# A change to a kernel

A Trainium2 kernel in raw Bass. Each change is traced through the code before it is run; then its result is given, and at the end why.

## The inputs

From the reference program:

~~~python
kernel_name = 'mk_gnn_preln_d2_gnn_r8_1e8d78'
~~~

The reference program's inputs, by name, type and shape:

~~~text
x: float32 [3750, 256]
src: int32 [120000]
dst: int32 [120000]
edge_type_8: int32 [120000]
L0_gnn_conv_weights: float32 [8, 4, 256, 64]
L0_gnn_attn_l: float32 [8, 4, 64]
L0_gnn_attn_r: float32 [8, 4, 64]
L0_gnn_h_bias: float32 [256]
L1_gnn_basis: float32 [4, 256, 256]
L1_gnn_comp: float32 [8, 4]
L1_gnn_loop_w: float32 [256, 256]
L1_gnn_h_bias: float32 [256]
L1_gnn_ln_gamma: float32 [256]
L1_gnn_ln_beta: float32 [256]
~~~

## The kernel

This version passes the check below. Parts that the changes do not touch are left out, as marked.

~~~python
from contextlib import ExitStack
import concourse.bass as bass
import numpy as np
from concourse import mybir
N, E, D, NREL, NH, HD = 3750, 120000, 256, 8, 4, 64
NB = 30
TAIL = N - (NB - 1) * 128
PAIRS = (E + NB * 255) // 256
CH = 2 * PAIRS
G = 32
KT = -(-CH // 128)
PAD = KT * 128 - CH
GROUPS = [(PAD, G - PAD)] + [(k, G) for k in range(G, KT * 128, G)]
SLOTS = E // 128 + NB
TWOS = (SLOTS - NB) // 2 * 2
# ... lines 16 to 23 stand in the diff
ROW0 = D + NH
WIDE = NREL * (ROW0 + NH)
CW = 424
FAR = 1048576.0
NEG = -1e30
CUT = 1e31
BIG = float(2.0**100)
F32, I32, BF16, FR = mybir.dt.float32, mybir.dt.int32, mybir.dt.bfloat16, mybir.dt.float32r
U8 = mybir.dt.uint8
UPPER = -4096
ND = 5
CUTS = 15
SIGNS = 21
TURN = 22
ALU = mybir.AluOpType
ACT = mybir.ActivationFunctionType
AX = mybir.AxisListType.X
VE, SE, SYE = mybir.EngineType.DVE, mybir.EngineType.Activation, mybir.EngineType.SP
def program(nc, x, src, dst, et, w0, al, ar, hb0, basis, comp, loopw, hb1, gam, bet, out):
    tab0 = nc.dram_tensor("tab0", [NB * 128 * NREL, ROW0], F32).ap()
    tab1 = nc.dram_tensor("tab1", [NB * 128 * NREL, D], F32).ap()
    bytes0, bytes1 = (t.rearrange("(o r) f -> o (r f)", o=1).bitcast(U8) for t in (tab0, tab1))
    w1d = [nc.dram_tensor(f"w1d{i}", [128, 2, 2304], F32).ap() for i in range(2)]
    sdst = nc.dram_tensor("sdst", [EP, 1], F32).ap()
    skey = nc.dram_tensor("skey", [EP, 1], F32).ap()
    okey = nc.dram_tensor("okey", [E], F32).ap()
    place = nc.dram_tensor("place", [N, 1], F32).ap()
    dlt = nc.dram_tensor("dlt", [KT * 128, 128], BF16).ap()
    typ = nc.dram_tensor("typ", [KT * 128, 128], BF16).ap()
    qd = nc.dram_tensor("qd", [KT * 128, 127], F32).ap()
    maskd = nc.dram_tensor("maskd", [6, KT, 4, 4, G], F32).ap()
    rtot = nc.dram_tensor("rtot", [ER], F32).ap()
    ctx = ExitStack()
    with ctx:
        def sb(name, shape, dt=F32):
            return ctx.enter_context(nc.sbuf_tensor(name, shape, dt))
        def sem(name):
            return ctx.enter_context(nc.semaphore(name))
        def over(name, shape, dt, at):
            return nc.alloc_sbuf_tensor_at(name, shape, dt, offset=at)[tuple(slice(None) for _ in shape)]
        X = sb("X", [128, NB, D])
        acc_at = nc.sbuf_base
        ACC = sb("ACC", [128, NB * ROW0])
        zx_at = nc.sbuf_base
        ZX = sb("ZX", [128, (2 * G + 2) * ROW0 + 4])[:, 4:(2 * G + 2) * ROW0 + 4]
        z_at = zx_at + 4 * ROW0 + 16
        Z = ZX[:, ROW0:(2 * G + 1) * ROW0]
        FE = Z.rearrange("p (s k f) -> p s k f", s=2, f=ROW0)
        STF = Z[:, 0:2 * NREL * ROW0].rearrange("p (s n) -> p s n", s=2)
        ST = [Z[:, a:a + 2 * NREL * ROW0].rearrange("p (s r f) -> p s r f", s=2, f=ROW0) for a in (0, G * ROW0)]
        z0 = 2 * NREL * ROW0
        W0 = Z[:, z0:z0 + 4096].rearrange("p (c n) -> p c n", c=2)
        BAS = Z[:, z0 + 4096:z0 + 6144].rearrange("p (c b o) -> p c b o", c=2, b=4)
        PRD = Z[:, z0 + 6144:z0 + 8192]
        oh_at = nc.sbuf_base
        OHZ = sb("OHZ", [128, 2 * G * 128])
        OH = OHZ.rearrange("p (s k d) -> p s k d", s=2, d=128)
        ERB = ACC[:, 6656:6656 + NB * 32]
        DLB = OHZ[:, G * 128:].bitcast(BF16).rearrange("p (s k e) -> p s k e", s=2, e=128)
        ALR = (OHZ[:, 4800:6848], Z[:, z0 + 4096:z0 + 6144])
        DN, SN, TN, KN, JN = (OHZ[0:ER, EC * i:EC * (i + 1)] for i in range(5))
        TK = OHZ[:, 4800:5824].rearrange("p (t e) -> p t e", e=128)
        TL = OHZ[:, 5824:6848].rearrange("p (t e) -> p t e", e=128)
        H = OHZ[:, 6848:7360].rearrange("p (s f) -> p s f", s=2)
        H1 = OHZ[:, 6144:6912].rearrange("p (s f) -> p s f", s=3)
        MR = OHZ[0:48, 7360:7872].rearrange("p (g h k) -> p g h k", g=4, h=4)
# ... lines 90 to 100 left out
        before, ident, after = IDX[:, 0:128], IDX[:, 1:129], IDX[:, 2:130]
# ... lines 102 to 304 left out
        s_nmean, s_sq, s_sg, s_first = (sem(f"s_{n}") for n in ("nmean", "sq", "sg", "first"))
# ... lines 306 to 323 left out
        d_fe = [[sem(f"d_fe{i}{j}") for j in range(4)] for i in range(2)]
        d_wj = [sem(f"d_wj{j}") for j in range(4)]
        d_out = sem("d_out")
        d_q = [sem(f"d_q{i}") for i in range(6)]
        d_r = [sem(f"d_r{i}") for i in range(4)]
        s_rk, d_rows = sem("s_rk"), sem("d_rows")
        NG = len(GROUPS)
        full = (NB - 1) * 128
        XS = ((0, 2), (2, 6), (6, 14), (14, 22), (22, NB - 1))
        NORMS = [(0, 2), (2, 6)] + [(a, a + 3) for a in range(6, NB, 3)]
        NPAIR = CH // 2
        NUNIT = len(UNITS)
        FIN = 11
        def x_of(k):
            return next((i for i, (a, b) in enumerate(XS) if k < b), len(XS))
        def norm_of(b):
            return next(i for i, (a, c) in enumerate(NORMS) if b < c) + 1
        def hx_of(layer, b, i):
            return HXA[:, i, b, :] if layer == 0 and b < ND else HX[layer][:, i, b % 2, :]
        def product_no(layer, b, j):
            if layer == 0 and b < ND:
                return 4 * b + j + 1 if j < 4 else 4 * ND + b + 1
            return 5 * b + j + 1 if layer == 0 else 5 * NB + 4 * b + j + 1
        def last_product(layer, b):
            return product_no(layer, b, 4 if layer == 0 else 3)
        def h_of(layer, b):
            return H[:, b % 2, :] if layer == 0 else H1[:, b % 3, :]
        def reuses_hx(layer, b):
            return b > 1 and (layer == 1 or b >= ND + 2)
        def pair_no(g, q):
            return (GROUPS[g][0] - PAD) // 2 + q
        def units_before(k):
            return sum(a < k for a, n in UNITS)
        def units_of(g):
            k0, n = GROUPS1[g]
            return range(units_before(k0), units_before(k0 + n))
        def quarters(g):
            return -(-GROUPS[g][1] // 8)
        def batch_no(g, c):
            return sum(quarters(i) for i in range(g)) + c // 8
        def halves(g):
            return 2 if GROUPS[g][1] > 4 else 1
        def scored(g, half):
            return sum(halves(i) for i in range(g)) + half + 1
        def all_scored(g):
            return scored(g, halves(g) - 1)
        def mask_loads(g):
            return 1 if GROUPS[g][1] == G else 4
        def added_in_turn(g):
            return 0 if GROUPS[g][1] <= 8 else 9 if g == NG - 1 else 4
        def cuts(g):
            return (6, 10, 14) if g == NG - 1 else (5, 8, 11)
        def fetched(g):
            return GROUPS[g][1] - (direct0(g) is not None)
        def landed(layer, g, k):
            if layer == 0:
                return d_fe[g % 2][0], sum(16 * fetched(i) for i in range(g % 2, g + 1, 2))
            before = sum(16 * fetched(i) for i in range(g % 2, NG, 2)) if k == 0 else 0
            return d_fe[g % 2][k], before + sum(16 * (part(i, c) == k) for i in range(g % 2, g + 1, 2) for c in range(GROUPS1[i][1])
                                               if not direct(GROUPS1[i][0] + c))
        def part(g, c):
            return c // 4 if g == len(GROUPS1) - 1 else c // 8
        def direct(k):
            return k in BY_SP or k in BY_ACT
        def place_of(k):
            by = BY_SP if k in BY_SP else BY_ACT
# ... lines 390 to 398 stand in the diff
        def direct_sem(g):
            return d_r[g % 4]
        def direct_uses(g):
            return sum(direct0(i) is not None for i in range(g % 4, g + 1, 4))
        def row_loads0(e, engine, g, first, last):
            k = direct0(g)
            c = GROUPS[g][0] + k
            if g >= 4 and first == 0:
                e.wait_ge(s_pair, pair_no(g - 4, k // 2) + 1)
            for p in range(first, last, 16):
                at = nc.values_load_multi_w_load_instructions(
                    ROWKEY0[c % 128:c % 128 + 1, c // 128 * 128 + p:c // 128 * 128 + p + 16], engines=[engine],
                    min_val=0, max_val=4 * ROW0 * (NB * 128 * NREL - 1), skip_runtime_bounds_check_because=
                    "a key is 8 times a node plus a type, or one of the padding's below 30000, times the bytes of a row")[1]
                for r, v in enumerate(at):
                    e.dma_start(rows0(g)[p + r:p + r + 1, k, :].bitcast(U8), bytes0[:, bass.ds(v, 4 * ROW0)]).then_inc(direct_sem(g), 16)
        def unit_of(k):
            return next(u for u, (a, n) in enumerate(UNITS) if a <= k < a + n)
        def rows_of(g, k):
            c = GROUPS1[g][0] + k
            return QROWS[place_of(c)[0]][:, :] if direct(c) else FE[:, g % 2, k, 0:D]
        def row_loads(e, engine, by, i, first, last):
            c = by[i]
            slot, use = place_of(c)
            if i >= 3 and first == 0:
                e.wait_ge(s_pair, NPAIR + unit_of(by[i - 3]) + 1)
            for p in range(first, last, 16):
                at = nc.values_load_multi_w_load_instructions(
                    ROWKEY[c % 128:c % 128 + 1, c // 128 * 128 + p:c // 128 * 128 + p + 16], engines=[engine],
                    min_val=0, max_val=4 * D * (NB * 128 * NREL - 1), skip_runtime_bounds_check_because=
                    "a key is 8 times a node plus a type, or one of the padding's below 30000, times the bytes of a row")[1]
                for r, v in enumerate(at):
                    e.dma_start(QROWS[slot][p + r:p + r + 1, :].bitcast(U8), bytes1[:, bass.ds(v, 4 * D)]).then_inc(d_q[slot], 16)
        def alone(b):
            return b % 5 in (0, 2)
        def so_far(b, kind):
            return sum(alone(k) == kind for k in range(b + 1))
        class Order:
            def __init__(self, own):
                self.own, self.count, self.past = own, {}, []
            def of(self, s=None):
                s = s or self.own
                self.count[s.num] = n = self.count.get(s.num, 0) + 1
                self.past = [(s, n), *self.past[:1]]
                return s, 1
            def last(self, k=1):
                return self.past[k - 1]
        def head_rows(n):
            return (lambda t: t.rearrange("p (h k) -> p h k", h=4),
                    lambda t: t.rearrange("p (h k) -> p h k", h=4)[:, :, 0],
                    lambda t: t.rearrange("p (h k) -> p h k", h=4)[:, :, n - 1])
        diag = FW, BW, MX, ZR
        cgv, g0, m0, fz, fe, fm = (g4[:, i, :] for i in range(6))
        rings = (6, 7, 1, 0), (6, 7, 1, 2, 3)
        def bank(p):
            return PB[rings[0][p % 4] if p < NPAIR else rings[1][(p - NPAIR) % 5]]
        def features(t, j):
            return t[:, 2 * ROW0 * j:2 * ROW0 * (j + 1)].rearrange("p (r f) -> p r f", f=ROW0)[:, :, 0:D]
        def two(t):
            return t.rearrange("p (r f) -> p r f", f=D)
        def heads(t):
            return t[:, :, 0:NREL * ROW0].rearrange("p c (r f) -> p c r f", f=ROW0)[:, :, :, D:ROW0]
        def stores(layer, b):
            return 16 * (NB // 2 * layer + b // 2 + 2 * layer * (b % 2))
        def by_chunk(t):
# ... lines 464 to 467 left out
        def _(sp):
# ... lines 469 to 502 left out
            for layer in range(2):
                to = (tab0, tab1)[layer].rearrange("(b p r) f -> b p r f", p=128, r=NREL)
                for b in range(NB):
# ... lines 506 to 518 left out
                    if b == NB - 1:
                        sp.wait_ge(s_e0, i + 1)
                        first, second = ((0, 3), (3, 6)) if layer == 0 else ((0, 4), (4, 6))
                        for k, rel in ((1, first), (3 - layer, second)):
# ... lines 523 to 543 left out
                            sp.dma_start(okey.rearrange("(p c) -> p c", c=EC)[p, :], KN[p, :]).then_inc(d_key, 16)
                        sp.wait_ge(s_key, 3)
                        for p in PARTS:
                            sp.dma_start(sdst[0:E, 0].rearrange("(p c) -> p c", c=EC)[p, :], JN[p, :]).then_inc(d_key, 16)
                    if layer == 0 and b == ND + 2:
                        sp.wait_ge(s_pad, 2)
                        sp.dma_start(skey[E:EP, 0].rearrange("(p c) -> p c", p=1), SN[0:1, 0:128]).then_inc(d_key, 16)
                        sp.dma_start(sdst[E:EP, 0].rearrange("(p c) -> p c", p=1), SN[0:1, 128:256]).then_inc(d_key, 16)
                    if layer == 0 and b == TURN:
                        sp.wait_ge(s_loc, 2)
                        sp.dma_start(dlt.rearrange("(t p) e -> p t e", p=128), TLB[:, :, :]).then_inc(d_dlt, 16)
                        sp.wait_ge(s_loc, 3)
                        sp.dma_start(typ.rearrange("(t p) e -> p t e", p=128), TYB[:, :, :]).then_inc(d_typ, 16)
                if layer == 1:
                    break
                sp.wait_ge(s_m, 2)
                sp.dma_start(qd.rearrange("(t p) e -> p t e", p=128), TK[:, :, 0:127]).then_inc(d_qd, 16)
                sp.wait_ge(s_mr, 1)
                sp.dma_start(maskd.rearrange("i t g h k -> (i t) (g h k)"), OHZ[0:48, 7360:7872]).then_inc(d_mk, 16)
                def load_targets(g):
                    k0, n = GROUPS[g]
                    sp.dma_start(DLB[:, g % 2, 0:n, :].rearrange("p k e -> p (k e)"),
                                 dlt[k0:k0 + n, :].rearrange("(o k) e -> o (k e)", o=1).to_broadcast([128, n * 128])
                                 ).then_inc(d_dlb[g % 2], 16)
                def load_types(g):
                    k0, n = GROUPS[g]
                    a = -(-n // 8)
                    sp.dma_start(TY[0:32 * a, g % 2, 0:128 * n // a],
                                 typ[k0:k0 + n, :].rearrange("(a k) e -> a (k e)", a=a).unsqueeze(1).to_broadcast([a, 32, 128 * n // a])
                                 ).then_inc(d_ty[g % 2], 16)
                def load_masks(g):
                    k0, n = GROUPS[g]
                    w = 4 // mask_loads(g)
                    for h in range(0, 4, w):
                        sp.dma_start(MK[:, :, n * h:n * h + n * w],
                                     maskd[:, k0 // 128, k0 % 128 // G, h:h + w, k0 % G:k0 % G + n].rearrange("(o i) h k -> o i (h k)", o=1)).then_inc(d_gm, 16)
                def load_steps(g):
                    k0, n = GROUPS[g]
                    sp.dma_start(QQ[0:4 * n, 1:128],
                                 qd[k0:k0 + n, :].unsqueeze(0).to_broadcast([4, n, 127])).then_inc(d_gq, 16)
                sp.wait_ge(d_dlt, 16)
                sp.wait_ge(s_er, 1)
                load_targets(0)
                sp.wait_ge(d_typ, 16)
                load_types(0)
                sp.wait_ge(d_mk, 16)
                load_masks(0)
                sp.wait_ge(d_qd, 16)
                load_steps(0)
                load_targets(1)
                load_types(1)
                sp.wait_ge(s_mm, 5 * NB)
                sp.wait_ge(s_ev, 3 * NB)
                sp.wait_ge(d_el, 16 * ND)
                sp.wait_ge(d_w1, 64)
                for i in range(2):
                    sp.wait_ge(d_tab[i], 16 * (NB // 2 + 2 * i))
                sp.wait_ge(s_w1p, 2)
                for g in range(NG):
                    if g + 1 < NG:
                        sp.wait_ge(s_z, g + 1)
                        load_masks(g + 1)
                        sp.wait_ge(s_mx, g + 1)
                        load_steps(g + 1)
                    if g + 2 < NG:
                        sp.wait_ge(s_sc, all_scored(g))
# ... lines 610 to 619 stand in the diff
                sp.wait_ge(d_w1, 64)
                sp.wait_ge(d_lws, 32)
                sp.wait_ge(s_pair, pair_no(NG - 2, G // 4))
                sp.dma_start(WX[1].bitcast(F32), w1d[1][:, :, 0:2048]).then_inc(d_wj[1], 16)
                sp.wait_ge(s_pair, pair_no(NG - 1, 0))
                sp.dma_start(WH[1].bitcast(F32), w1d[0][:, :, 0:2048]).then_inc(d_wj[0], 16)
            for i in range(2):
                sp.wait_ge(d_tab[i], 16 * (NB + 4 * i))
            sp.wait_ge(s_rk, 1)
            sp.wait_ge(s_sc, all_scored(NG - 1))
            for i in range(len(BY_SP)):
                row_loads(sp, SYE, BY_SP, i, 0, 128)
            for b in range(4, NB - 1, 5):
                sp.wait_ge(s_ap, so_far(b, True))
                sp.wait_ge(s_pl, so_far(b, False))
                sp.dma_start(out[(b - 4) * 128:(b + 1) * 128, :].rearrange("(b p) f -> p b f", p=128),
                             X[:, b - 4:b + 1, :]).then_inc(d_out, 16)
            sp.wait_ge(s_ap, so_far(NB - 1, True))
            sp.wait_ge(s_pl, so_far(NB - 3, False))
            sp.dma_start(out[25 * 128:28 * 128, :].rearrange("(b p) f -> p b f", p=128), X[:, 25:28, :]).then_inc(d_out, 16)
            sp.wait_ge(s_pl, so_far(NB - 1, False))
            sp.dma_start(out[28 * 128:full, :], X[:, NB - 2, :]).then_inc(d_out, 16)
            sp.dma_start(out[full:N, :], X[0:TAIL, NB - 1, :]).then_inc(d_out, 16)
            sp.wait_ge(d_out, 8 * 16)
        @block.gpsimd
        def _(pool):
            o = Order(o_pool)
            pool.memset(IDX[:, :], 0.0).then_inc(*o.of())
            pool.memset(MX[:, :], 0.0).then_inc(*o.of())
            pool.memset(ZR[:, :], 0.0).then_inc(*o.of())
            pool.memset(ones[:, :], 1.0).then_inc(*o.of())
            pool.memset(zer[:, :], 0.0).then_inc(*o.of())
            pool.memset(QQ[:, :], 0.0).then_inc(*o.of())
            pool.memset(sp4[:, :], 0.0).then_inc(*o.of())
            pool.memset(cnp[:, :], 0.0).then_inc(*o.of())
            pool.iota(iob[:, :], [[1, 128]], base=0, channel_multiplier=0,
                      allow_small_or_imprecise_dtypes=True).then_inc(*o.of())
            pool.iota(io30[:, :], [[1, NB]], base=0, channel_multiplier=0,
                      allow_small_or_imprecise_dtypes=True).then_inc(*o.of())
            pool.iota(key16[:, :], [[32, 4], [1, 4]], base=0, channel_multiplier=0,
                      allow_small_or_imprecise_dtypes=True).then_inc(*o.of())
            pool.iota(kid[:, :], [[128, KT]], base=0, channel_multiplier=1,
                      allow_small_or_imprecise_dtypes=True).then_inc(*o.of())
            pool.wait_ge(*o.last())
            pool.affine_select(out=ident[:, :], in_=ident[:, :], compare_op=ALU.not_equal, fill=1.0,
                               base=0, pattern=[[-1, 128]], channel_multiplier=1).then_inc(*o.of(s_const))
            pool.affine_select(out=MX[:, :], in_=MX[:, :], compare_op=ALU.not_equal, fill=1.0,
                               base=-127, pattern=[[-1, 128]], channel_multiplier=1).then_inc(*o.of())
            pool.affine_select(out=ZR[:, :], in_=ZR[:, :], compare_op=ALU.not_equal, fill=1.0,
                               base=127, pattern=[[-1, 128]], channel_multiplier=1).then_inc(*o.of(s_const))
            for j in range(4):
                pool.wait_ge(d_w[j], 16)
            pool.dma_start(cmp_[:, :], comp.rearrange("(o r) b -> o (r b)", o=1).to_broadcast([128, 32])).then_inc(d_m, 16)
            pool.wait_ge(s_zero, 2)
            pool.dma_start(nxi[0:ER - 1, :], dst[EC:E].rearrange("(p c) -> p c", c=EC)[:, 0:1]).then_inc(d_e[2], 16)
            pool.wait_ge(s_wx, 8)
            for c in range(2):
                pool.wait_ge(d_a[c], 16)
            for i in range(8):
                a, c, u = i // 4, i // 2 % 2, i % 2
                n = slice(1024 * u, 1024 * u + 1024)
                if i > 1:
                    pool.wait_ge(s_fr, i - 1)
                pool.tensor_tensor(PRD[:, n], W0[:, c, n], ALR[a][:, n], ALU.mult).then_inc(*o.of(s_fm))
            pool.wait_ge(d_b, 32)
            pool.wait_ge(d_m, 16)
            pool.wait_ge(s_wh, 8)
            pool.wait_ge(s_fr, 8)
            def relation_weights(c, relations):
                for r in relations:
                    w = (PRD, W0[:, 0, :])[c][:, 256 * r:256 * r + 256]
                    pool.tensor_scalar(w, BAS[:, c, 0, :], cmp_[:, 4 * r:4 * r + 1], None, ALU.mult).then_inc(*o.of())
                    for b in range(1, 4):
                        pool.wait_ge(*o.last())
                        pool.tensor_scalar(MT[:, 512:768], BAS[:, c, b, :], cmp_[:, 4 * r + b:4 * r + b + 1],
                                           None, ALU.mult).then_inc(*o.of())
                        pool.wait_ge(*o.last())
                        pool.tensor_tensor(w, w, MT[:, 512:768], ALU.add).then_inc(
                            *o.of(s_w1p if r == NREL - 1 and b == 3 else None))
            relation_weights(0, range(NREL))
            relation_weights(1, range(5))
            pool.wait_ge(s_flag, 1)
            pool.wait_ge(d_key, 8 * 16)
            pool.wait_ge(d_lws, 32)
            sort_if_needed(pool)
            pool.wait_ge(s_off, 1)
            for t in range(KT):
                at = bass.IndirectOffsetOnAxis(ap=offi[:, t:t + 1], axis=0)
                pool.indirect_dma_start(TD[:, t, :], None, sdst, at).then_inc(d_off, 16)
                pool.indirect_dma_start(TK[:, t, :], None, skey, at).then_inc(d_off, 16)
            pool.wait_ge(d_off, 16 * 2 * KT)
            pool.tensor_scalar(ROWKEY0[:, :].rearrange("p (t e) -> p t e", e=128), TK[:, :, :], 4.0 * ROW0, None, ALU.mult).then_inc(*o.of())
            pool.wait_ge(*o.last())
            relation_weights(1, range(5, NREL))
            def fetch(layer, g, tab, width):
# ... lines 715 to 722 stand in the diff
                    if (layer and direct(k0 + k)) or (layer == 0 and k == direct0(g)):
                        continue
                    at = bass.IndirectOffsetOnAxis(ap=KI[:, k0 + k:k0 + k + 1], axis=0)
                    to = FE[:, g % 2, k, 0:width] if layer else rows0(g)[:, k, :]
                    pool.indirect_dma_start(to, None, tab, at).then_inc(d_fe[g % 2][part(g, k) * layer], 16)
            pool.wait_ge(s_mm, 5 * NB)
            pool.wait_ge(s_ev, 3 * NB)
            pool.wait_ge(s_kt, KT)
            pool.wait_ge(d_el, 16 * ND)
            pool.wait_ge(d_w1, 64)
            for i in range(2):
                pool.wait_ge(d_tab[i], 16 * (NB // 2 + 2 * i))
            for g in range(NG):
                fetch(0, g, tab0, ROW0)
            pool.wait_ge(s_es, NG)
            for t in range(KT):
                at = bass.IndirectOffsetOnAxis(ap=offi1[:, t:t + 1], axis=0)
                pool.indirect_dma_start(TD[:, t, :], None, sdst, at).then_inc(d_off, 16)
                pool.indirect_dma_start(ERM[:, 128 * t:128 * t + 128], None, skey, at).then_inc(d_off, 16)
            pool.wait_ge(d_off, 16 * 4 * KT)
            pool.tensor_tensor(TD[:, :, :], TD[:, :, :], lo1[:, :].unsqueeze(2).to_broadcast([128, KT, 128]),
                               ALU.subtract).then_inc(*o.of(s_loc))
            pool.wait_ge(s_eg, NG)
            pool.tensor_scalar(ROWKEY[:, :], ERM[:, :], 4.0 * D, None, ALU.mult).then_inc(*o.of(s_rk))
            pool.wait_ge(s_kt, KT + 4)
            pool.tensor_copy(KI[:, :], TDF).then_inc(*o.of(s_loc))
            pool.wait_ge(s_mm, 9 * NB)
            pool.wait_ge(s_ev, 6 * NB)
            for i in range(2):
                pool.wait_ge(d_tab[i], 16 * (NB + 4 * i))
            pool.wait_ge(*o.last())
            for g in range(len(GROUPS1)):
                fetch(1, g, tab1, D)
            for b in range(NB):
                if not alone(b):
                    pool.wait_ge(s_first, so_far(b, False))
                    pool.tensor_tensor(X[:, b, :], X[:, b, :], ACC[:, ROW0 * b:ROW0 * b + D], ALU.add).then_inc(*o.of(s_pl))
        @block.vector
        def _(dv):
            o = Order(o_dve)
            dv.memset(X[:, NB - 1, :], 0.0).then_inc(*o.of(s_zero))
            dv.memset(nxi[:, :], 1 << 20).then_inc(*o.of(s_zero))
            dv.wait_ge(s_const, 1)
            dv.tensor_copy(idb[:, :], ident[:, :]).then_inc(*o.of())
            dv.tensor_copy(pid[:, 0:1], kid[:, 0:1]).then_inc(*o.of())
            dv.wait_ge(*o.last())
            dv.tensor_scalar(pid[:, 1:2], pid[:, 0:1], 28, 2, ALU.bitwise_and, ALU.logical_shift_right).then_inc(*o.of())
            dv.wait_ge(*o.last())
            dv.tensor_scalar(pid[:, 0:1], pid[:, 0:1], 99, None, ALU.bitwise_and).then_inc(*o.of())
            dv.wait_ge(*o.last())
            dv.tensor_copy(own[:, :], pid[:, :]).then_inc(*o.of())
            dv.wait_ge(*o.last())
            dv.tensor_scalar(pick[:, :], key16[:, :], own[:, 0:1], None, ALU.is_equal).then_inc(*o.of(s_pick))
            def norm_scale(a, b, no):
                dv.wait_ge(*o.last())
                dv.tensor_scalar(ve[:, a:b], mv[:, a:b, 1], 1e-5, None, ALU.add).then_inc(*o.of(s_ve))
                dv.wait_ge(s_sd, no)
                dv.reciprocal(rs[:, a:b], sd[:, a:b]).then_inc(*o.of())
                dv.wait_ge(*o.last())
                dv.scalar_tensor_tensor(nmr[:, a:b], mv[:, a:b, 0], -1.0, rs[:, a:b], ALU.mult,
                                        ALU.mult).then_inc(*o.of(s_nm))
            def first_stats(k):
                dv.wait_ge(d_x[x_of(k)], 16)
                dv.wait_ge(*o.last(2))
                dv.bn_stats(st6[:, k, :], X[:, k, :]).then_inc(*o.of())
# ... lines 788 to 1087 left out
            for b in range(NB):
# ... lines 1089 to 1105 left out
                elif b == ND - 1:
# ... lines 1107 to 1110 left out
                elif b > 3 and b + 5 < NB:
# ... lines 1112 to 1135 left out
            def load_places(g):
                k0, n = GROUPS[g]
                at = nc.values_load_multi_w_load_instructions(
                    b260[k0 // 128:k0 // 128 + 1, k0 % 128 // 2:(k0 % 128 + n) // 2], engines=[VE],
                    min_val=0, max_val=(NB - 1) * ROW0, skip_runtime_bounds_check_because=
                    "the number of the block is clamped to NB - 1 on the chip")[1]
# ... lines 1142 to 1180 left out
            def attend(g):
                k0, n = GROUPS[g]
                R, s = 4 * n, g % 2
                hk, first, final = head_rows(n)
# ... lines 1185 to 1188 left out
                if direct0(g) is not None:
# ... lines 1190 to 1196 left out
                dv.tensor_tensor(cgv, first(mf), sp4[:, :], ALU.add).then_inc(*o.of())
                dv.wait_ge(*o.last(2))
                dv.tensor_tensor(g0, first(gr), sp4[:, :], ALU.add).then_inc(*o.of())
# ... lines 1200 to 1218 left out
                dv.tensor_tensor(first(L), first(L), g0, ALU.max).then_inc(*o.of())
# ... lines 1220 to 1228 left out
                dv.tensor_copy(first(Fr), cgv).then_inc(*o.of())
# ... lines 1230 to 1233 left out
                dv.tensor_tensor(m0, cgv, first(tb[:, 0:R]), ALU.max).then_inc(*o.of())
# ... lines 1235 to 1241 left out
                dv.tensor_tensor(fz, fz, first(co), ALU.mult).then_inc(*o.of(s_z))
# ... lines 1243 to 1278 left out
            for g in range(NG):
# ... lines 1280 to 1304 left out
                for c in range(8, n, 8):
# ... lines 1306 to 1309 left out
                    elif c == 16:
# ... lines 1311 to 1397 left out
            def stats(first):
                for b in range(first, first + 10):
# ... lines 1400 to 1411 left out
            for first in range(0, NB, 10):
                if first == 0:
                    norm_scale(10, 20, FIN + NB + 1)
                blocks = range(first, first + 10)
# ... lines 1416 to 1427 left out
                if first == 10:
# ... lines 1429 to 1433 left out
        def _(ac):
# ... lines 1435 to 1464 left out
            for layer in range(2):
# ... lines 1466 to 1474 left out
                for j in range(4 if layer == 0 else 0):
                    n = slice(512 * j, 512 * j + 512)
                    for c in range(2):
                        i = 2 * j + c
                        ac.wait_ge(s_wm, i + 1)
                        ac.activation(features(WH[0][:, c, :], j), two(MT[:, 512 * (i % 4):512 * (i % 4) + 512]), ACT.Copy).then_inc(*o.of(s_wh))
                    if j in (0, 2):
                        upper(layer, j // 2)
                for b in range(NB):
                    columns(layer, b, 1)
                    if b + 1 < NB and (b or layer):
                        upper(layer, b + 1)
                    columns(layer, b, 2)
                    columns(layer, b, 3)
                    if layer == 0 and ND <= b < ND + 10:
                        if b == ND:
                            ac.wait_ge(s_fr, 8)
                            ac.wait_ge(s_key, 3)
                        for k in (1 + 2 * (b - ND), 2 + 2 * (b - ND)):
                            ac.wait_ge(*o.last(2))
                            ac.activation(OHZ[0:ER, 4800 + EC * (1 - k % 2):5760 + EC * (1 - k % 2)], JN, ACT.Sign, bias=inc[0:ER, k:k + 1], scale=-1.0,
                                          accum_out=cnp[0:ER, k:k + 1]).then_inc(*o.of(s_sg if k == SIGNS - 1 else None))
                    if layer == 0 and b == 0:
                        root(2, 6, 2)
                    if layer == 0 and b == ND - 1:
                        ac.wait_ge(s_wm, 9)
                        ac.activation(weh[:, :, :].rearrange("p c n -> p (c n)"), MT[:, 0:128], ACT.Copy).then_inc(*o.of(s_wh))
                        up = MT[:, 0:128].rearrange("p (c n) -> p c n", c=2)
                        ac.activation(heads(WH[0]), up[:, :, 0:32].rearrange("p c (r h) -> p c r h", h=4), ACT.Copy).then_inc(*o.of(s_wh))
                        ac.activation(WH[0][:, :, NREL * ROW0:WIDE], up[:, :, 32:64], ACT.Copy).then_inc(*o.of(s_wh))
                    if layer == 1 and b + 2 < NB:
                        root(b + 2, b + 3, FIN + b + 2)
                    if b + 2 < NB:
                        relu(layer, b + 2)
                    if layer == 0 and b >= 3 and b % 3 == 0 and b + 3 < NB:
                        root(b + 3, b + 6, 3 + (b - 3) // 3)
                if layer == 1:
                    break
                def turned(g):
                    d = DLB[:, g % 2, 0:GROUPS[g][1], :].rearrange("p k e -> p (k e)")
                    ac.wait_ge(d_dlb[g % 2], 16 * (g // 2 + 1))
                    ac.activation(d, d, ACT.Abs, bias=kid[:, 0:1], scale=-1.0).then_inc(*o.of())
                    ac.wait_ge(*o.last())
                    ac.activation(d, d, ACT.Relu, bias=ones[:, 0:1], scale=-1.0).then_inc(*o.of(s_tu))
                def stage(g):
                    k0, n = GROUPS[g]
                    at = nc.values_load_multi_w_load_instructions(
                        b32[k0 // 128:k0 // 128 + 1, k0 % 128 // 2:(k0 % 128 + n) // 2], engines=[SE],
                        min_val=0, max_val=(NB - 1) * 32, skip_runtime_bounds_check_because=
                        "the number of the block is clamped to NB - 1 on the chip")[1]
                    if g:
                        ac.wait_ge(s_sc, all_scored(g - 1))
                    for q in range(n // 2):
                        ac.activation(ERG[:, q, :].rearrange("p (i r) -> p i r", i=3), ER3[:, :, bass.ds(at[q], 32)],
                                      ACT.Copy).then_inc(*o.of(s_eg if q == n // 2 - 1 else None))
                turned(0)
                ac.wait_ge(s_er, 1)
                ac.wait_ge(s_blk, 1)
                stage(0)
                ac.wait_ge(s_w1p, 2)
                ac.wait_ge(s_mm, 5 * NB)
                ac.wait_ge(d_el, 16 * ND)
                ac.wait_ge(d_w1, 64)
                for i in range(2):
                    ac.wait_ge(d_tab[i], 16 * (NB // 2 + 2 * i))
                for g in range(NG):
# ... lines 1541 to 1558 stand in the diff
                    ac.activation(EX[0:R, :], ZR[0:R, :], ACT.Exp).then_inc(*o.of(s_xr))
                ac.activation(sm[:, 0, 0:1], ones[:, 0:1], ACT.Sqrt).then_inc(*o.of())
                ac.wait_ge(s_oh, batch_no(NG - 1, G))
                for i in range(2):
                    ac.wait_ge(s_pt, KT + i + 1)
                    ac.activation(DL[:, 512 * i:512 * i + 512], PB[2 + i][:, :], ACT.Copy).then_inc(*o.of(s_kt))
            def own_rows(b):
                if b:
                    ac.wait_ge(s_tr, 2 * NB + b)
                ac.activation(ERM[:, 0:256], X[:, b, :], ACT.Relu, bias=nmr[:, b:b + 1], scale=rs[:, b:b + 1]).then_inc(*o.of(s_h))
            ac.wait_ge(s_pt, KT + 4)
            ac.wait_ge(s_rk, 1)
            own_rows(0)
            for i in range(2):
# ... lines 1573 to 1579 stand in the diff
                    ac.wait_ge(s_mm, 9 * NB + b)
# ... lines 1581 to 1587 stand in the diff
            ac.wait_ge(s_add, NPAIR + NUNIT)
            for b in range(NB):
                a = ACC[:, ROW0 * b:ROW0 * b + D]
                if b < 20:
                    ac.activation(a, a, ACT.Gelu).then_inc(*o.of(s_ge))
                else:
                    ac.activation(a, a, ACT.Gelu, accum_out=sm[:, 0, b:b + 1]).then_inc(*o.of(s_ge))
            def scaled(first):
                ac.wait_ge(s_nm, FIN + NB + first // 10)
                for b in range(first, first + 10):
                    a = ACC[:, ROW0 * b:ROW0 * b + D]
                    if not alone(b):
                        ac.activation(a, a, ACT.Identity, bias=nmr[:, b:b + 1], scale=rs[:, b:b + 1]).then_inc(*o.of(s_id))
            def taken(first):
                for b in range(first, first + 10):
                    if alone(b):
                        i = so_far(b, True) - 1
                        ac.wait_ge(s_wt, NG + i + 1)
                        ac.activation(X[:, b, :], PB[1 + i % 4][:, 0:D], ACT.Copy).then_inc(*o.of(s_ap))
            root(0, 10, FIN + NB)
            root(10, 20, FIN + NB + 1)
            scaled(0)
            ac.wait_ge(s_nmean, 1)
            for b in range(20, NB):
                if b >= 22:
                    ac.wait_ge(s_sq, b - 21)
                ac.activation(H0[:, b % 2, :], ACC[:, ROW0 * b:ROW0 * b + D], ACT.Square, bias=sm[:, 1, b:b + 1],
                              accum_out=mv[:, b, 1:2]).then_inc(*o.of(s_sq))
            taken(0)
            scaled(10)
            taken(10)
            root(20, NB, FIN + NB + 2)
            scaled(20)
            taken(20)
        @block.tensor
        def _(pe):
            def flip(layer, b):
                s, i = b % 2, NB * layer + b
                pe.wait_ge(s_h, i + 1)
                if b > 1:
                    pe.wait_ge(s_lo, i - 1)
                pe.transpose(PB[6 + s][:, 0:128], h_of(layer, b)[:, 0:128], ident[:, :])
                pe.transpose(PB[6 + s][:, 128:256], h_of(layer, b)[:, 128:256], ident[:, :]).then_inc(s_tr, 1)
            def product(upper, lower, to, parts):
                for i, hx in enumerate((upper, lower)):
                    for c in range(2):
                        for u in range(2 - i):
                            last = pe.matmul(to, hx[:, 128 * c:128 * c + 128], parts[u](c),
                                             start=(i == 0 and c == 0 and u == 0), stop=(i == 1 and c == 1))
                last.then_inc(s_mm, 1)
            def columns(layer, b, j):
                i = NB * layer + b
                if b == 0 and layer == 0:
                    pe.wait_ge(s_wh, 2 * j + 2)
                    pe.wait_ge(s_wx, 2 * j + 2)
                if b == 0 and layer == 1 and j > 1:
                    pe.wait_ge(s_kt, KT + j - 1)
                if b == 0 and layer == 1 and j == 0:
                    pe.wait_ge(d_wj[0], 16)
                    pe.wait_ge(d_wj[1], 16)
                if b == ND and layer == 0 and j == 0:
                    pe.wait_ge(s_wh, 11)
                    pe.wait_ge(s_wx, 11)
                if j == 0:
                    pe.wait_ge(s_hi, i + 1)
                    pe.wait_ge(s_lo, i + 1)
                if b and j == 0:
                    pe.wait_ge(s_e0, i)
                elif j == 4:
                    pe.wait_ge(s_tl, b)
                elif b:
# ... lines 1659 to 1662 left out
                elif b < ND:
# ... lines 1664 to 1690 left out
            for b in range(NB):
# ... lines 1692 to 1699 left out
                elif b == ND - 1:
# ... lines 1701 to 1870 left out
~~~

## The check

Each version is built for the chip and then run in the instruction-level simulator with its race detector on. The run must end, and the outputs must be finite and agree with the reference within bounds. A version can fail by a data race, a semaphore race, a deadlock, NaN or inf, wrong values, a read of memory that it has not written, or a refusal by the build. The simulator fills memory that was never written with NaN and refuses most reads of bytes that still belong to an earlier tile.

## Change 1, to the kernel above

~~~diff
--- before.py
+++ after.py
@@ -16,8 +16,8 @@
 GROUPS1 = [(k, min(G, SLOTS - k)) for k in range(0, SLOTS, G)]
 UNITS = [(k, 2) for k in range(0, TWOS, 2)] + [(k, 1) for k in range(TWOS, SLOTS)]
 ENT = 2 * NB + 1
-BY_SP = [47 * j + 46 for j in range(20)]
-BY_ACT = [52 * j + 50 for j in range(18)]
+BY_SP = [88 * j + 84 for j in range(11)]
+BY_ACT = [90 * j + 150 for j in range(9)]
 ER, EC = 125, 960
 PARTS = (slice(0, 112), slice(112, ER))
 EP = E + 128
@@ -390,9 +390,9 @@
             i = by.index(k)
             return 3 * (by is BY_ACT) + i % 3, i // 3
         def direct0(g):
-            return None if g < 3 else (0, 31, 31, 0)[g % 4]
+            return 31 if g > 3 and g % 4 == 2 else None
         def base0(g):
-            return (-1 if g else 0, 33, 0, 32)[g % 4]
+            return (-1 if g else 0, 32, 0, 32)[g % 4]
         def rows0(g):
             a, n = ROW0 * (base0(g) + 1), GROUPS[g][1]
             return ZX[:, a:a + n * ROW0].rearrange("p (k f) -> p k f", f=ROW0)
@@ -610,10 +610,9 @@
                         load_targets(g + 2)
                         sp.wait_ge(s_ty, all_scored(g))
                         load_types(g + 2)
-                    if g % 2 and g + 3 < NG:
-                        row_loads0(sp, SYE, g + 3, 0, 64)
-                    elif g and g % 2 == 0 and g + 2 < NG:
-                        row_loads0(sp, SYE, g + 2, 64, 128)
+                    for ahead, first, last in ((3, 0, 48), (2, 48, 96), (1, 96, 128)):
+                        if g + ahead < NG and direct0(g + ahead) is not None:
+                            row_loads0(sp, SYE, g + ahead, first, last)
                 sp.wait_ge(s_fx, NG)
                 for i, t in enumerate((hb0, hb1, gam, bet)):
                     sp.dma_start(rows[:, i, :], t.rearrange("(o n) -> o n", o=1).to_broadcast([128, D])).then_inc(d_rows, 16)
@@ -715,8 +714,8 @@
                 k0, n = (GROUPS, GROUPS1)[layer][g]
                 for k in range(n):
                     if layer == 0 and g >= 2 and k != direct0(g):
-                        past = base0(g) + k - base0(g - 2)
-                        if past in (0, 8, 16, 24, 28) or k == (direct0(g) == 0):
+                        past = max(0, base0(g) + k - base0(g - 2))
+                        if past in (8, 16, 24, 28) or k == 0:
                             pool.wait_ge(s_pair, min(pair_no(g - 2, past // 2 + 2 if past >= 24 else past // 8 * 4 + 4), pair_no(g - 1, 0)))
                     if layer and k % 8 == 0 and g >= 2:
                         pool.wait_ge(s_pair, NPAIR + units_before(k0 - 2 * G + k + (16 if g == len(GROUPS1) - 1 else 8)))
@@ -1541,18 +1540,8 @@
                     k0, n = GROUPS[g]
                     R = 4 * n
                     if g + 1 < NG:
-                        if g % 2 and g > 1:
-                            row_loads0(ac, SE, g, 112, 128)
-                        elif g % 2 == 0 and g > 1:
-                            row_loads0(ac, SE, g + 1, 48, 64)
                         turned(g + 1)
                         stage(g + 1)
-                        if g % 2 and g + 2 < NG:
-                            row_loads0(ac, SE, g + 2, 0, 48)
-                        elif g % 2 == 0 and g > 1:
-                            row_loads0(ac, SE, g + 1, 64, 112)
-                    elif g % 2:
-                        row_loads0(ac, SE, g, 112, 128)
                     ac.wait_ge(s_z, g + 1)
                     ac.activation(fe, fz, ACT.Exp).then_inc(*o.of(s_fx))
                     ac.wait_ge(s_zr, g + 1)
@@ -1573,7 +1562,6 @@
                 ac.wait_ge(d_tab[i], 16 * (NB + 4 * i))
             ac.wait_ge(s_sc, all_scored(NG - 1))
             ac.wait_ge(s_ef, NG)
-            row_loads(ac, SE, BY_ACT, 0, 0, 128)
             for b in range(NB):
                 ac.wait_ge(s_hm, 2 * NB + b + 1)
                 if b:
@@ -1581,7 +1569,7 @@
                 ac.activation(HXL[:, 0, :], ERM[:, 256:512], ACT.Copy).then_inc(*o.of(s_hi))
                 if b + 1 < NB:
                     own_rows(b + 1)
-                for n in range(8 + 5 * b, min(13 + 5 * b, 8 * len(BY_ACT))):
+                for n in range(3 * b, min(3 * b + 3, 8 * len(BY_ACT))):
                     row_loads(ac, SE, BY_ACT, n // 8, n % 8 * 16, n % 8 * 16 + 16)
             ac.activation(sm[:, 0, 0:1], ones[:, 0:1], ACT.Gelu).then_inc(*o.of())
             ac.wait_ge(s_tl, 3 * NB)
~~~

### Trace

**Step 1. Inventory.**
- Hunk 1: `BY_SP` becomes 84, 172, ..., 964 (11 slots). `BY_ACT` becomes 150, 240, ..., 870 (9 slots). Touches `QROWS`, `d_q`, `landed(1, ...)`.
- Hunk 2: `direct0` is 31 only for g = 6, 10, ..., 30. `base0` of g%4==1 goes from 33 to 32. Touches `ZX` rows, `d_r`, `d_fe`.
- Hunk 3: SP issues all direct rows of layer 0 in thirds 0..48, 48..96, 96..128.
- Hunk 4: the condition for `s_pair` waits in `fetch(0, ...)`.
- Hunk 5: ACT loses all its `row_loads0` calls.
- Hunk 6: ACT loses the up-front `row_loads(..., 0, 0, 128)`.
- Hunk 7: ACT chunk range becomes `range(3 * b, min(3 * b + 3, 72))`.

**Step 2. Constants.** PAIRS = 127650//256 = 498, CH = 996, KT = 8, PAD = 28. GROUPS has (28,4) and 31 groups of 32, so NG = 32. SLOTS = 967, TWOS = 936, GROUPS1 has 31 groups and the last is (960,7). NPAIR = 498, NUNIT = 468 + 31 = 499.

**Step 3. Slot lists.** Do the lists collide or leave the range? SP: 84, 172, 260, 348, 436, 524, 612, 700, 788, 876, 964. ACT: 150, 240, 330, 420, 510, 600, 690, 780, 870. They are disjoint and 964 < 967. Slot 964 is in the last group at c = 4, `part` = 4//4 = 1. `fetch` skips it, and `landed` leaves it out through `not direct(...)`, so both sides count 2 for that part. Its key is at `ROWKEY[68, 896+p]`, inside KT*128 = 1024.

**Step 4. Row ranges in layer 0.** In Z rows: g%4==0 uses -1..30 (g=0 uses 0..3), g%4==1 uses 32..63, g%4==2 uses 0..31, g%4==3 uses 32..63. `ZX` has 66 rows, numbered -1..64, so everything fits. Adjacent groups have opposite halves and never overlap. Row 31 belongs to g%4==2 alone, so its earlier user is g-4. `row_loads0` waits `pair_no(g - 4, 15) + 1`, which covers slots 30 and 31. For g=6 that is all of g=2, whose row 31 came by Pool.

**Step 5. First use of row 32 by g=1.** Group 1 has no `s_pair` wait. Row 32 is the start of `ST[1]` (offset G*ROW0). Pool waits `d_tab[i]` at 16*(15+2i), `s_ev` 90, `d_el` and `d_w1` 64 before any fetch; layer 0 stages in `ST[0]`, and what stands in row 32 is `BAS`, whose store `d_w1` 64 shows complete. Closed by those waits.

**Step 6. Pool waits, g=4 over g=2.** k=0: past = max(0, -1) = 0, k==0, wait `pair_no(2,4)`, slots 0..7. k=1..8 write rows 0..7: covered. k=9: past 8, wait 8 pairs; k=17: 12 pairs; k=25: past 24, 14 pairs, slots 0..27, rows 24..27 written by k=25..28. k=29: 16 pairs, rows 28..30. All covered.

**Step 7. g=6 over g=4.** past = k+1. k=0: past 1, wait 1//8*4+4 = 4 pairs, slots 0..7 = rows -1..6; k=0..6 write rows 0..6. k=7: past 8, 8 pairs, rows up to 14. k=15 and k=23 follow the same pattern; k=23 waits 14 pairs, rows up to 26, and k=23..26 write 23..26. k=27: 16 pairs, rows 27..30. k=31 is skipped as direct.
Odd groups: past = k, waits at 0, 8, 16, 24, 28. For g=2, past 0 gives min(4, `pair_no(1,0)` = 2) = 2, all of group 0. The last group, 31 over 29, is the same as 3 over 1.

**Step 8. Shared `d_fe`.** Can increments of g+2 fill the count of g? Every g >= 2 now waits at k=0 for pairs of g-2, which start only after its rows have landed. The expected sum uses `fetched(g)` = 31 for direct groups and Pool issues 31. The DVE wait on the landing is in left-out lines.

**Step 9. Direct loads on SP.** For group 6: trip g=3 issues 0..48, g=4 issues 48..96, g=5 issues 96..128. All bounds are multiples of 16, so 128 rows load once each: 2048 increments per use. For group 30: trips 27, 28, 29. `direct_uses` counts only non-None groups, 7 in all, on `d_r[2]`. Group 10's first row waits for pair 15 of group 6, so uses do not mix. The first `ROWKEY0` read follows SP's `s_w1p` 2 wait, and Pool waited on the key write before the weights that raise it.

**Step 10. Deadlock on SP?** The g=3 wait on pairs of group 2 stood at the same place before. New: the last third comes in trip 5, after `s_z` 6, `s_mx` 6 and `all_scored(5)`, `s_ty`. Could `all_scored(5)` need attend(6), which needs these rows? ACT's `stage(6)` itself waits `all_scored(5)` and supplies ERG for the scores of 6, so group 5's scoring comes first. `s_z` 6 and `s_mx` 6 are attend(5). Masks(6) and steps(6) were issued earlier in the same trip. No cycle is visible.

**Step 11. Removed ACT work.** Along with the loads go their `s_pair` waits. Remaining ACT writes keep their own guards: `turned` waits `d_dlb`, `stage` waits `s_sc`, `fe` waits `s_z`, and `s_zr` stands before what follows. Nothing printed relied on the removed waits.

**Step 12. Layer 1 on ACT.** Chunks: b=0 gives n=0..2, b=23 gives 69..71, so all 72 are issued. j=0 (unit 75) finishes at b=2; j=1 (unit 120) at b=5; j=4 (unit 255) at b=13; j=8 (unit 435) at b=23. Block b needs `s_mm` 9*NB+b, that is b own-row products, which PE places in left-out lines. The old lists required b=6 before unit 129, b=14 before 259 and b=23 before 415; with about 16 units a block, b=5 before 120 is in keeping. Reverse direction: j=3 starts at b=8 waiting unit 75, j=6 at b=16 waiting 210, j=8 at b=21 waiting 300. The old ones were b=8 waiting 103 and b=20 waiting 311. The new waits are looser. The spacing on PE remains unseen.

**Step 13. Slots of `QROWS`.** Each of six slots has one `d_q`; reuse at i >= 3 waits the unit of i-3, on one issuing engine. First ACT loads still follow `s_rk`, `s_ef` and `all_scored`. SP's last, i=10, waits the unit of 700 (350), well before 964's unit 496.

**Step 14. WX[1]/WH[1] reload.** SP waits on pairs of groups 30 and 31. Their bases are 0 and 32, both unchanged, so whatever overlay stands there sees the same rows as before.

**Step 15. Weighing.** No fault was found. The riskiest access is the early DMA into row 31 while groups 4 and 5 are live; it is closed by bases -1 and 32 and by `pair_no(g - 4, k // 2) + 1`. The leftover risk is the PE order of own rows against unit 120, in unseen lines. The forecast is a pass.

Verdict before the run: it passes the check (chance of passing: 87 in 100).

### Result

The version passed the check. It also gave the right result on a Trainium2 chip.

## Why change 1 passed

A near version failed with a semaphore race:

~~~text
SemaphoreRace: Pool (I-8728) increments semaphore 233:d_fe10 from 512 to 528 and is not ordered after DVE (I-15836)'s wait for it >= 512, which can be met by Pool (I-8530) (incremented it to 16), Pool (I-8533) (incremented it to 32), Pool (I-8536) (incremented it to 48), Pool (I-8539) (incremented it to 64), Pool (I-8542) (incremented it to 80), Pool (I-8545) (incremented it to 96), Pool (I-8548) (incremented it to 112), Pool (I-8551) (incremented it to 128), Pool (I-8554) (incremented it to 144), Pool (I-8557) (incremented it to 160), Pool (I-8560) (incremented it to 176), Pool (I-8563) (incremented it to 192), Pool (I-8566) (incremented it to 208), Pool (I-8569) (incremented it to 224), Po [cut]
~~~

From that version to this one:

~~~diff
--- before.py
+++ after.py
@@ -18,5 +18,5 @@
 ENT = 2 * NB + 1
 BY_SP = [88 * j + 84 for j in range(11)]
-BY_ACT = [90 * j + 60 for j in range(10)]
+BY_ACT = [90 * j + 150 for j in range(9)]
 ER, EC = 125, 960
 PARTS = (slice(0, 112), slice(112, ER))
@@ -393,5 +393,5 @@
             return 31 if g > 3 and g % 4 == 2 else None
         def base0(g):
-            return (-1 if g else 0, 33, 0, 32)[g % 4]
+            return (-1 if g else 0, 32, 0, 32)[g % 4]
         def rows0(g):
             a, n = ROW0 * (base0(g) + 1), GROUPS[g][1]
@@ -715,6 +715,6 @@
                 for k in range(n):
                     if layer == 0 and g >= 2 and k != direct0(g):
-                        past = base0(g) + k - base0(g - 2)
-                        if past in (0, 8, 16, 24, 28) or k == (direct0(g) == 0):
+                        past = max(0, base0(g) + k - base0(g - 2))
+                        if past in (8, 16, 24, 28) or k == 0:
                             pool.wait_ge(s_pair, min(pair_no(g - 2, past // 2 + 2 if past >= 24 else past // 8 * 4 + 4), pair_no(g - 1, 0)))
                     if layer and k % 8 == 0 and g >= 2:
@@ -1563,5 +1563,4 @@
             ac.wait_ge(s_sc, all_scored(NG - 1))
             ac.wait_ge(s_ef, NG)
-            row_loads(ac, SE, BY_ACT, 0, 0, 128)
             for b in range(NB):
                 ac.wait_ge(s_hm, 2 * NB + b + 1)
@@ -1571,5 +1570,5 @@
                 if b + 1 < NB:
                     own_rows(b + 1)
-                for n in range(8 + 3 * b, min(11 + 3 * b, 8 * len(BY_ACT))):
+                for n in range(3 * b, min(3 * b + 3, 8 * len(BY_ACT))):
                     row_loads(ac, SE, BY_ACT, n // 8, n % 8 * 16, n % 8 * 16 + 16)
             ac.activation(sm[:, 0, 0:1], ones[:, 0:1], ACT.Gelu).then_inc(*o.of())
~~~

The fragile place is `d_fe[1][0]`, shared by all odd groups in layer 0. Group 1 fetches 32 rows, so its count is 32 × 16 = 512; the next increment, 512 to 528, is group 3's first fetch.

In the near version `base0` gave group 1 base 33 and group 3 base 32, so `past` at k = 0 was -1. The test `k == (direct0(g) == 0)` still held, since `False` equals 0, but `past // 8 * 4 + 4` came to 0. Pool then waited only for `pair_no(1, 0)` = 2, the pairs of group 0. Nothing tied group 3's first DMA to DVE's wait for group 1, exactly as the message reports.

Now both bases are 32, `past` is 0 and Pool waits for `pair_no(1, 4)` = 6, four pairs of group 1, which need that group's rows. `max(0, ...)` does the same for groups with g % 4 == 0 from 4 on, whose base -1 lies below the earlier base 0.

The deciding rule is that an increment which a wait did not count must be ordered after that wait or after the increments it counted; the message reports the missing order after the wait. The Trainium skill's DMA page gives the hazard behind it: two DMAs in flight on one semaphore can fill each other's count. The near version on a chip: not run.

The trace in hindsight. The forecast was right. Step 8 decided it: it asked whether "increments of g+2" can fill the count of g and closed it with "Every g >= 2 now waits at k=0 for pairs of g-2". Steps 6 and 7 gave the numbers.

Step 14 is false in "SP waits on pairs of groups 30 and 31": `pair_no(NG - 2, G // 4)` is 474 and `pair_no(NG - 1, 0)` is 482, eight pairs and all sixteen of group 30, none of group 31.

Steps 8, 10 and 12 rested partly on left-out DVE and PE lines. The result settles the doubts about a cycle on SP and about PE's spacing before unit 120 for this version. Step 15 named row 31 as riskiest; the near run failed at the k = 0 wait.

To carry over. When a change shifts the row bases of groups that share a DMA semaphore, compute the first fetch's wait for each residue of the group number, negative offsets included, and check that it requires a pair of the group that last used that semaphore, or that the fetch is otherwise ordered after that group's wait or after the increments the wait counted.
